# Rescheduling the sync engine's loads of gate vectors, second-layer bias, MoE constants and late-row zeroing in phase A, with a split semaphore

A Trainium2 kernel in raw Bass, reviewed for correctness before it was run.

## The reference

~~~python
import numpy as np
import jax
import jax.numpy as jnp
def _softmax(x, axis=-1):
    return jax.nn.softmax(x, axis=axis)
def _gelu(x):
    return jax.nn.gelu(x, approximate=True)
def _silu(x):
    return jax.nn.silu(x)
def _sigmoid(x):
    return jax.nn.sigmoid(x)
def _layernorm(x, axis=-1, eps=1e-05):
    m = jnp.mean(x, axis=axis, keepdims=True)
    v = jnp.var(x, axis=axis, keepdims=True)
    return (x - m) / jnp.sqrt(v + eps)
def _scatter_add(tgt, idx, src, axis=0):
    return tgt.at[idx].add(src)
def _segment_sum(src, seg, n):
    return jax.ops.segment_sum(src, seg, n)
kernel_name = 'mk_gnn_ffn_d1_gnn_r32_635c2d'
def setup_inputs(seed: int=0):
    np.random.seed(seed)
    _w = jnp.asarray
    def _rec_inputs():
        import jax
        import jax.numpy as jnp
        _gk = jax.random.key(seed)
        x = -8.776e-05 + 1 * jax.random.normal(jax.random.fold_in(_gk, 1), (10000, 512), jnp.float32)
        src = jax.random.randint(jax.random.fold_in(_gk, 2), (5000,), 0, 10000, jnp.int32)
        dst = jax.random.randint(jax.random.fold_in(_gk, 3), (5000,), 0, 10000, jnp.int32)
        _o = jnp.argsort(dst, stable=True)
        src = src[_o]
        dst = dst[_o]
        edge_type_2 = jax.random.randint(jax.random.fold_in(_gk, 12), (5000,), 0, 2, jnp.int32)
        return (x, src, dst, edge_type_2)
    x, src, dst, edge_type_2 = _rec_inputs()
    def _L0_gnn_setup():
        import jax, jax.numpy as jnp
        import numpy as np
        NUM_RELATIONS = 2
        NUM_BASES = 30
        HIDDEN = 512
        N_NODES = 10000
        N_EDGES = 5000
        def rgcn_gate_layer(x, row, col, edge_type, basis, att, gate_w, root, bias):
            H = x.shape[1]
            w = jnp.einsum('rb,bio->rio', att, basis)
            x_j = x[col]
            msgs = []
            for r in range(NUM_RELATIONS):
                gate = jax.nn.sigmoid(x_j @ gate_w[r, :, 0])
                msgs.append(gate[:, None] * x_j @ w[r])
            msg = jnp.where((edge_type == 0)[:, None], msgs[0], msgs[1])
            agg = jax.ops.segment_sum(msg, row, num_segments=x.shape[0])
            return agg + x @ root + bias
        key = jax.random.key(seed)
        ks = jax.random.split(key, 16)
        H, R, B = (HIDDEN, NUM_RELATIONS, NUM_BASES)
        bound = 1.0 / np.sqrt(B * H)
        u = lambda k, shape: jax.random.uniform(k, shape, jnp.float32, -bound, bound)
        inp = {'x': jax.random.normal(ks[0], (N_NODES, H), jnp.float32), 'edge_index': jax.random.randint(ks[1], (2, N_EDGES), 0, N_NODES, jnp.int32), 'edge_type': jax.random.randint(ks[2], (N_EDGES,), 0, R, jnp.int32), 'basis1': u(ks[3], (B, H, H)), 'att1': u(ks[4], (R, B)), 'gate_w1': u(ks[5], (R, H, 1)), 'root1': u(ks[6], (H, H)), 'bias1': u(ks[7], (H,)), 'basis2': u(ks[8], (B, H, H)), 'att2': u(ks[9], (R, B)), 'gate_w2': u(ks[10], (R, H, 1)), 'root2': u(ks[11], (H, H)), 'bias2': u(ks[12], (H,))}
        return inp
    _L0_gnn_all = _L0_gnn_setup()
    _L0_gnn_in = {k: v for k, v in _L0_gnn_all.items() if k in ('basis1', 'att1', 'gate_w1', 'root1', 'bias1', 'basis2', 'att2', 'gate_w2', 'root2', 'bias2')}
    del _L0_gnn_all
    def _L0_ffn_setup():
        import jax, jax.numpy as jnp
        import numpy as np
        B, S, D, F, E, NS, K = (2, 64, 512, 64, 8, 2, 2)
        key = jax.random.key(seed)
        ks = jax.random.split(key, 6)
        scale = 0.02
        def p(k, shape):
            return jax.random.normal(k, shape, jnp.float32) * scale
        return {'x': jax.random.normal(ks[0], (B, S, D), jnp.float32), 'gate_w': p(ks[1], (E, D)), 'gate_b': jnp.zeros((E,), jnp.float32), 'sw1': p(ks[2], (NS, F, D)), 'sb1': jnp.zeros((NS, F), jnp.float32), 'sw2': p(ks[3], (NS, D, F)), 'sb2': jnp.zeros((NS, D), jnp.float32), 'rw1': p(ks[4], (E, F, D)), 'rb1': jnp.zeros((E, F), jnp.float32), 'rw2': p(ks[5], (E, D, F)), 'rb2': jnp.zeros((E, D), jnp.float32)}
    _L0_ffn_all = _L0_ffn_setup()
    _L0_ffn_in = {k: v for k, v in _L0_ffn_all.items() if k in ('gate_w', 'gate_b', 'sw1', 'sb1', 'sw2', 'sb2', 'rw1', 'rb1', 'rw2', 'rb2')}
    del _L0_ffn_all
    return {'x': x, 'src': src, 'dst': dst, 'edge_type_2': edge_type_2, 'L0_gnn_basis1': _L0_gnn_in['basis1'], 'L0_gnn_att1': _L0_gnn_in['att1'], 'L0_gnn_gate_w1': _L0_gnn_in['gate_w1'], 'L0_gnn_root1': _L0_gnn_in['root1'], 'L0_gnn_bias1': _L0_gnn_in['bias1'], 'L0_gnn_basis2': _L0_gnn_in['basis2'], 'L0_gnn_att2': _L0_gnn_in['att2'], 'L0_gnn_gate_w2': _L0_gnn_in['gate_w2'], 'L0_gnn_root2': _L0_gnn_in['root2'], 'L0_gnn_bias2': _L0_gnn_in['bias2'], 'L0_ffn_gate_w': _L0_ffn_in['gate_w'], 'L0_ffn_gate_b': _L0_ffn_in['gate_b'], 'L0_ffn_sw1': _L0_ffn_in['sw1'], 'L0_ffn_sb1': _L0_ffn_in['sb1'], 'L0_ffn_sw2': _L0_ffn_in['sw2'], 'L0_ffn_sb2': _L0_ffn_in['sb2'], 'L0_ffn_rw1': _L0_ffn_in['rw1'], 'L0_ffn_rb1': _L0_ffn_in['rb1'], 'L0_ffn_rw2': _L0_ffn_in['rw2'], 'L0_ffn_rb2': _L0_ffn_in['rb2']}
def reference(x, src, dst, edge_type_2, L0_gnn_basis1, L0_gnn_att1, L0_gnn_gate_w1, L0_gnn_root1, L0_gnn_bias1, L0_gnn_basis2, L0_gnn_att2, L0_gnn_gate_w2, L0_gnn_root2, L0_gnn_bias2, L0_ffn_gate_w, L0_ffn_gate_b, L0_ffn_sw1, L0_ffn_sb1, L0_ffn_sw2, L0_ffn_sb2, L0_ffn_rw1, L0_ffn_rb1, L0_ffn_rw2, L0_ffn_rb2):
    import jax
    import jax.numpy as jnp
    def _L0_gnn_ref(x, edge_index, edge_type, basis1, att1, gate_w1, root1, bias1, basis2, att2, gate_w2, root2, bias2):
        import jax, jax.numpy as jnp
        import numpy as np
        NUM_RELATIONS = 2
        NUM_BASES = 30
        HIDDEN = 512
        N_NODES = 10000
        N_EDGES = 5000
        def rgcn_gate_layer(x, row, col, edge_type, basis, att, gate_w, root, bias):
            H = x.shape[1]
            w = jnp.einsum('rb,bio->rio', att, basis)
            x_j = x[col]
            msgs = []
            for r in range(NUM_RELATIONS):
                gate = jax.nn.sigmoid(x_j @ gate_w[r, :, 0])
                msgs.append(gate[:, None] * x_j @ w[r])
            msg = jnp.where((edge_type == 0)[:, None], msgs[0], msgs[1])
            agg = jax.ops.segment_sum(msg, row, num_segments=x.shape[0])
            return agg + x @ root + bias
        row, col = (edge_index[0], edge_index[1])
        h = jax.nn.relu(rgcn_gate_layer(x, row, col, edge_type, basis1, att1, gate_w1, root1, bias1))
        out = rgcn_gate_layer(h, row, col, edge_type, basis2, att2, gate_w2, root2, bias2)
        return out
    def _L0_ffn_ref(x, gate_w, gate_b, sw1, sb1, sw2, sb2, rw1, rb1, rw2, rb2):
        import jax, jax.numpy as jnp
        import numpy as np
        B, S, D, F, E, NS, K = (2, 64, 512, 64, 8, 2, 2)
        b, s, d = x.shape
        t = x.reshape(-1, d)
        T = t.shape[0]
        hs = jax.nn.gelu(jnp.einsum('td,nfd->ntf', t, sw1) + sb1[:, None, :], approximate=False)
        shared = jnp.einsum('ntf,ndf->td', hs, sw2) + sb2.sum(axis=0)
        logits = t @ gate_w.T + gate_b
        probs = jax.nn.softmax(logits, axis=-1)
        top_v, top_i = jax.lax.top_k(probs, K)
        cw = jnp.zeros_like(probs).at[jnp.arange(T)[:, None], top_i].add(top_v)
        hr = jax.nn.gelu(jnp.einsum('td,efd->etf', t, rw1) + rb1[:, None, :], approximate=False)
        oe = jnp.einsum('etf,edf->etd', hr, rw2) + rb2[:, None, :]
        routed = jnp.einsum('etd,te->td', oe, cw)
        return (shared + routed).reshape(b, s, d)
    edge_index = jnp.stack([src, dst])
    x = x + _L0_gnn_ref(_layernorm(x, axis=-1), edge_index, edge_type_2, L0_gnn_basis1, L0_gnn_att1, L0_gnn_gate_w1, L0_gnn_root1, L0_gnn_bias1, L0_gnn_basis2, L0_gnn_att2, L0_gnn_gate_w2, L0_gnn_root2, L0_gnn_bias2)
    x = x + _L0_ffn_ref(_layernorm(x, axis=-1)[None], L0_ffn_gate_w, L0_ffn_gate_b, L0_ffn_sw1, L0_ffn_sb1, L0_ffn_sw2, L0_ffn_sb2, L0_ffn_rw1, L0_ffn_rb1, L0_ffn_rw2, L0_ffn_rb2)[0]
    return x
_drawn_inputs = setup_inputs
def setup_inputs(seed=0):
    import zlib
    import numpy as np
    out = dict(_drawn_inputs(seed))
    spreads = {'L0_ffn_gate_b': (0.0, 0.59),
     'L0_ffn_sb1': (0.0, 0.676),
     'L0_ffn_sb2': (0.0, 0.1),
     'L0_ffn_rb1': (0.0, 0.8),
     'L0_ffn_rb2': (0.0, 0.281)}
    factors = {'L0_gnn_basis1': 8.0,
     'L0_gnn_att1': 8.0,
     'L0_gnn_gate_w1': 26.628,
     'L0_gnn_root1': 8.0,
     'L0_gnn_bias1': 8.0,
     'L0_gnn_basis2': 8.0,
     'L0_gnn_att2': 8.0,
     'L0_gnn_gate_w2': 38.203,
     'L0_gnn_root2': 7.123,
     'L0_gnn_bias2': 8.0,
     'L0_ffn_rw1': 4.964,
     'L0_ffn_rw2': 4.666}
    for name, (base, spread) in spreads.items():
        noise = np.random.default_rng([zlib.crc32(name.encode()), seed]).standard_normal(out[name].shape)
        drawn = base * np.exp(spread * noise) if base else spread * noise
        out[name] = jnp.asarray(drawn.astype(out[name].dtype))
    for name, factor in factors.items():
        out[name] = (out[name] * factor).astype(out[name].dtype)
    return out
~~~

## The kernel before

This version passed the check below.

Parts that the change does not touch are left out, as marked.

~~~python
import itertools
from contextlib import ExitStack
import concourse.bass as bass
from concourse import mybir
F32 = mybir.dt.float32
F32R = mybir.dt.float32r
I32 = mybir.dt.int32
I16 = mybir.dt.int16
ALU = mybir.AluOpType
ACT = mybir.ActivationFunctionType
AX_X = mybir.AxisListType.X
P = 128
EPS = 1e-5
class Pos:
    def __init__(self, k, i=None, step=0):
        self.k, self.i, self.step = k, i, step
    def __add__(self, n):
        return Pos(self.k + n, self.i, self.step)
    def times(self, a, b=0):
        c = a * self.k + b
        return c if self.i is None else self.i * (a * self.step) + c
    def div(self, n):
# ... lines 23 to 30 left out
def gnn_moe_kernel(nc, x, src, dst, etype, basis, att, gate_w, root, bias,
                   moe_gate_wT, moe_gate_b, w1T, sb1, rb1, w2T, sb2, rb2, out):
    N, H = x.shape
    E = src.shape[0]
    KC = H // P
    QT = 4
    NB = basis[0].shape[0]
    R = att[0].shape[0]
    NE = rb1.shape[0]
    FH = w1T.shape[1]
    FC = FH // P
    NT = N // P + 1
    TAIL = N - P
    NG = NT // 2
    assert N % P and NT == 2 * NG + 1 and NT % 8 == 7
    PW = 2 * P
    NPAIR = (E + R * (PW - 1)) // PW
    ET = 2 * NPAIR
    assert NPAIR % 2 == 1
    ER, EC = 125, E // 125
    ISUB = 120 // NB
    BP = NB * ISUB
    BMAIN = BP // 16 * 16
    CS = P // 4
    EARLY = 28
    TURN_AT, REPEATS_AT, W_SPLIT_AT = 34, 42, [68, 64]
    ROOT2_AT, QUARTERS = 36, 4
    LEADS = {19: -4, 15: -3, 11: -2, 0: -1}
    TRASH = N
    NQ = N // (4 * P) + 1
    QLAST = 3
    LATE, LATE2 = 5, 11
    NA, NC = NT - LATE, NT - LATE2
# ... lines 64 to 66 left out
    SA, SB, SL, SC, SD, SE = "A", "B", "late A", "C", "D", "late C"
    FORMED = [0, 2]
    y1 = nc.dram_tensor("y1", (N + PW, H), F32, kind="Internal").ap()
    z = nc.dram_tensor("z", (N + PW, H), F32, kind="Internal").ap()
    records = nc.dram_tensor("records", (P * ET + P * EC, 2), I32, kind="Internal").ap()
    src_rows = nc.dram_tensor("src_rows", (ET, P), I16, kind="Internal").ap()
    w_dram = [nc.dram_tensor(f"w_dram{l}", (CS // 2, 4, 2 * R * ISUB, H), F32, kind="Internal").ap() for l in range(2)]
    ctx = ExitStack()
    with ctx:
# ... lines 76 to 90 left out
        before = sb("before", [P, P])
        gatew = [sb(f"gatew{l}", [P, R, H]) for l in range(2)]
        bias_b = [sb(f"bias_b{l}", [P, H]) for l in range(2)]
        att_c = sb("att_c", [BP, 2, R])
# ... lines 95 to 165 left out
        yout_at = top[0]
        yout = sb("yout", [P, 2, 2, H])
        xn_at = top[0]
        xn_a = sb("xn_a", [P, 2, H])
        th_a, tl_a = sb("th", [P, 2, H], F32R), sb("tl", [P, 2, H], F32R)
        xe_at = top[0]
        gx = sb("gx", [P, 6, H])
        xn_e = sb("xn_e", [P, 4, H])
        eh_at = top[0]
        eh, el = sb("eh", [P, 2, H], F32R), sb("el", [P, 2, H], F32R)
        same_at = top[0]
        same = sb("same", [P, 2, 2, PW], F32R)
        msg = sb("msg", [P, 4, H])
        stage1, s2 = place("stage1", [P, KC, H], at=xe_at)
        assert s2 <= top[0]
        scratch_at = top[0]
        scratch = sb("scratch", [P, H])
        assert top[0] <= nc.sbuf_usable_end, (top[0], nc.sbuf_usable_end)
        th, tl = (th_a, th_b), (tl_a, tl_b)
        tfull, f1 = place("tfull", [P, KC, QT * P], at=xe_at)
        z0, _ = place("z0", [P, QT, H], at=xe_at)
        cwt, f2 = place("cwt", [P, 2, QT * P], F32R, at=f1)
        lgt0, _ = place("lgt0", [P, QT * P], at=f1 + 4 * QT * P)
        tth0, f12 = place("tth0", [P, KC, QT * P], F32R, at=f2)
        tn, f3 = place("tn", [P, QT, H], at=eh_at)
        zr, f4 = place("zr", [P, 4, QT, H], at=root2_end)
        tth, f5 = place("tth", [P, 2, KC, QT * P], F32R, at=late)
        ttl, f6 = place("ttl", [P, 2, KC, QT * P], F32R, at=xy_at)
        gel, f7 = place("gel", [P, 2, QT * P], at=yout_at)
        gsc, f8 = place("gsc", [P, 2, QT * P], at=f7)
        gth, f9 = place("gth", [P, FC, QT * P], F32R, at=m_at)
        gtl, f10 = place("gtl", [P, FC, QT * P], F32R, at=xn_at)
        lgt, f11 = place("lgt", [P, QT * P], at=f10)
        assert f12 <= eh_at and f3 <= same_at and f4 <= m_at and f5 <= root2_end
        assert f6 <= yout_at and f8 <= xn_at and f9 <= xy_at and f11 <= xe_at
        top[0] = same_at
        gwp = sb("gwp", [P, KC, 32])
        lgs = sb("lgs", [P, QT, NE])
        qbn = sb("qbn", [P, 2, QT, 6])
        qmv = sb("qmv", [P, 2, QT, 2])
        qrstd = sb("qrstd", [P, 2, QT])
        qnmr = sb("qnmr", [P, 2, QT])
        lg = sb("lg", [P, QT, NE])
        lg2 = sb("lg2", [P, QT, NE])
        mx = sb("mx", [P, QT])
        ex = sb("ex", [P, QT, NE])
        sm = sb("sm", [P, QT])
        rc = sb("rc", [P, QT])
        pr = sb("pr", [P, QT, NE])
        mx8 = sb("mx8", [P, QT, 8])
        topv = sb("topv", [P, QT, 8])
        rest = sb("rest", [P, QT, NE])
        cw = sb("cw", [P, QT, NE])
        cwh = sb("cwh", [P, QT, NE], F32R)
        cw3 = sb("cw3", [P, QT, 4, P // 4])
        assert top[0] <= scratch_at, (top[0], scratch_at)
        bank = [ctx.enter_context(nc.psum_tensor(f"bank{i}", [P, 512], F32)) for i in range(8)]
        tpb, outb, wb, cnt = bank[0:2], bank[2:4], bank[4:6], bank[6]
        downb = [*wb, *tpb]
        spreadb = [bank[7], *wb, cnt]
        firstb = [bank[7], cnt, *outb]
        def sem(name):
            return ctx.enter_context(nc.semaphore(name))
        s_edges = sem("edges_loaded")
        s_bias = sem("first_bias_loaded")
        s_small = sem("gates_and_second_bias_loaded")
        s_root = [sem("root1_loaded"), sem("root2_loaded")]
        s_pool = sem("pool_consts")
        s_const = sem("consts_made")
        s_apart = [sem("vector_waited"), sem("gpsimd_waited")]
        s_zero_rows = sem("trash_rows_zeroed")
        s_chain = sem("vector_chain")
        s_rooth = sem("root_hi")
        s_rootl = sem("root_lo")
        s_cnt = sem("relation_counted")
        s_pos = sem("positions_known")
        s_fill = sem("records_filled")
        s_rec = sem("record_scattered")
        s_recl = sem("records_loaded")
        s_slots = sem("slots_unpacked")
        s_turned = sem("src_slots_turned")
        s_row16 = sem("src_rows_evacuated")
        s_srow = sem("src_rows_stored")
        s_srcb = sem("src_rows_broadcast")
        s_same = sem("same_known")
        s_sidx = sem("scatter_rows_known")
        s_xin = [sem(f"tile_pair_loaded{i}") for i in range(4)]
        s_stat = sem("stats_known")
        s_norm = sem("tile_normalised")
        s_tp = sem("transposed")
        s_hi = sem("hi_written")
        s_lo = sem("lo_written")
        s_mm = sem("product_done")
        s_y = sem("y_written")
        s_msg = sem("message_written")
        s_ystore = [sem(f"y_stored{i}") for i in range(2)]
        s_late = sem("late_rows_added")
        s_late2 = [sem(f"late_rows_added{i}") for i in range(5)]
        s_gx = [sem(f"gathered{i}") for i in range(6)]
        s_est = sem("edge_stats_known")
        s_xn = sem("edge_rows_normalised")
        s_gate = sem("gate_logit")
        s_sig = sem("gate_value")
        s_eh = sem("gated_hi")
        s_el = sem("gated_lo")
        s_scat = [sem(f"scattered{j}") for j in range(2)]
        s_bin = [sem(f"basis_loaded{i}") for i in range(2)]
        s_w = sem("w_rows_formed")
        s_wv = sem("w_rows_evacuated")
        s_wst = [sem(f"w_stored{i}") for i in range(2)]
        s_wl = sem("w_loaded")
        s_wh = sem("w_hi")
        s_wlo = sem("w_lo")
        s_bn = sem("tile_moments")
        s_ag = sem("tile_mean_and_variance")
        s_rs = sem("pair_rstd")
        s_ebn = sem("edge_moments")
        s_eag = sem("edge_mean_and_variance")
        s_ers = sem("edge_variance_raised")
        s_erp = sem("edge_rstd")
        s_dup = sem("repeats_counted")
        s_qbn = sem("group_moments")
        s_qag = sem("group_mean_and_variance")
        s_qrs = sem("group_rstd")
        s_rt = sem("router_step")
        s_stw = sem("expert_weights_loaded")
        s_ewh = sem("expert_weights_hi")
        s_ewl = sem("expert_weights_lo")
        s_sm2 = sem("moe_small_loaded")
        s_qs = sem("moe_small_made")
        s_zin = [sem(f"x_loaded{i}") for i in range(4)]
# ... lines 297 to 331 left out
        START = {SA: A0, SB: B0, SL: L0 - NA, SC: C0, SD: D0, SE: E0 - NC}
        NODES_BEFORE = {SA: 0, SL: 0, SC: NT, SE: NT}
        PAIRS_BEFORE = {SB: 0, SD: NPAIR}
        LAYER = {SA: 0, SB: 0, SL: 0, SC: 1, SD: 1, SE: 1}
        LAST = {SA: NA - 1, SC: NC - 1}
        STORES = [[(n // 2 + 1 - i) // 2 for i in range(2)] for n in (NA, NC)]
# ... lines 338 to 373 left out
        def walk(eng, phase, step):
# ... lines 375 to 380 left out
            for t in range(stop, LAST[phase] + 1):
                step(Step(phase, Pos(t)))
        zero_rows = [[(y1, r) for r in range(NA * P, N + PW, P)], [(z, r) for r in range(NC * P, N + PW, P)]]
        LATE_DMAS = (LATE + 1) // 2
        def chunk_end(layer):
# ... lines 386 to 403 left out
        def late2_added(eng):
            for k in range(5):
                eng.wait_ge(s_late2[k], 16 * (len(LATE2_PAIRS[k::4]) if k < 4 else 1))
        LAST_E = len(late2_steps) - 1
        def is_tail(st):
# ... lines 409 to 418 left out
            return QLAST if q.i is None and q.k == NQ - 1 else QT
        def missing(q):
            return q.i is None and q.k >= NQ
        FIRST = 3
        def q_rows(table, q):
            if q.i is None and q.k == NQ - 1:
                return table[N - QLAST * P:N, :].rearrange("(p j) d -> p j d", j=QLAST)
            groups = table[0:QT * P * (NQ - 1), :].rearrange("(q p j) d -> q p j d", p=P, j=QT)
            if q.i is None:
                return groups[q.k]
            return groups[bass.ds(q.times(1), 1)].rearrange("q p j d -> p (q j) d")
        def turn_bank(q, k):
            return firstb[k] if q.i is None and q.k == 0 else tpb[k % 2]
        def turned_hi(q, k):
            return tth0[:, k, :] if q.i is None and q.k == 0 else tth[:, q.mod(2), k, :]
        def out_bank(st):
            return (wb if st.phase == SE else outb)[st.T.mod(2)]
        def logit_rows(q):
            return lgt0 if q.i is None and q.k == 0 else lgt
        def z_added(eng, q):
            if q.i is None and q.k == 0:
                eng.wait_ge(s_zx, 1)
            else:
                wait(eng, s_zadd[q.mod(4)], q.div(4).times(16, 0 if q.mod(4) == 0 else 16))
        block = ctx.enter_context(nc.Block())
        @block.sync
        def _(sp):
            def load_pair(phase, g):
                gg = g + (NG + 1) * LAYER[phase]
                tiles = 1 if g.i is None and g.k == NG else 2
                table = x if phase == SA else y1
                sp.dma_start(xin[:, gg.mod(4), 0:tiles, :], pair_rows(table, g, tiles)).then_inc(s_xin[gg.mod(4)], 16)
            def load_basis(layer, c):
                cg, u = c + CS * layer, c.div(2)
                rows = basis[layer].rearrange("b (s i) o -> (b s) i o", s=ISUB)\
                    .rearrange("p (u j c) o -> c p u j o", j=4, c=2)[c.mod(2)]
                for q in (slice(0, BMAIN), slice(BMAIN, BP)):
                    if u.i is None:
                        source = rows[q, u.k]
                    else:
                        source = rows[q, bass.ds(u.times(1), 1)].rearrange("p u j o -> p (u j) o")
                    sp.dma_start(basis_t[q, cg.mod(2), :, :], source).then_inc(s_bin[cg.mod(2)], 16)
            def store_w(layer, u):
                ug = u + CS // 2 * layer
                wait(sp, s_wv, ug.times(1, 1))
                for j in range(4):
                    if u.i is None:
                        dst_rows = w_dram[layer][u.k, j]
                    else:
                        dst_rows = w_dram[layer][bass.ds(u.times(1), 1), j].rearrange("u m o -> (u m) o")
                    sp.dma_start(dst_rows, wevac[32 * j:32 * j + 2 * R * ISUB, ug.mod(2), :]).then_inc(s_wst[ug.mod(2)], 16)
            def step(st):
                if st.phase == SC and st.t.i is None and st.t.k == 0:
                    scattered(sp, 0)
                    for g in range(4):
                        sp.wait_ge(s_norm, min(NT, 2 * (NG - 3 + g) + 2))
                        load_pair(SC, Pos(g))
                        if g < FORMED[1]:
                            sp.wait_ge(s_w, CS + g + 1)
                            load_basis(1, Pos(g + 2))
                    store_w(1, Pos(0))
                if st.phase == SA and st.t.i is None:
                    since = st.t.k - (ROOT2_AT - 4)
                    if since == 0:
                        sp.dma_start(stage1[:], root[1].rearrange("(k p) o -> p k o", p=P)).then_inc(s_root[1], 16)
                    if since in (2, 4, 6, 8):
                        load_gate((since - 2) // 4, since // 2 % 2)
                    if since == 10:
                        load_bias(1, s_small)
                    if 11 <= since < 11 + len(zero_rows[0]):
                        zero_late_row(0, since - 11)
                    if since == 20:
                        load_moe_small()
                j = st.t.mod(2)
                c = w_step(st)
                if j == 0:
                    more = st.t.i is not None or st.g.k + 4 <= NG
                    if st.phase == SC and st.t.i is None and st.g.k + 4 == NA // 2:
                        sp.wait_ge(s_late, 16 * LATE_DMAS)
                    if more:
                        if st.phase == SA:
                            wait(sp, s_norm, st.n.times(1, 2))
                        else:
                            wait(sp, s_tp, st.T.times(1, 2))
                        load_pair(st.phase, st.g + 4)
                    if (st.t.i is not None or st.t.k > 1):
                        store_pair(st.phase, st.g + (-1))
                if c is not None:
                    if st.t.i is not None or st.t.k < chunk_end(st.layer) - 4:
                        wait(sp, s_w, c.times(1, 1))
                        load_basis(st.layer, st.t.div(2) + (FORMED[st.layer] + 2))
                    if st.t.mod(4) == 3:
                        store_w(st.layer, st.t.div(4) + FORMED[st.layer] // 2)
                if st.t.i is None and st.t.k - chunk_end(st.layer) in (-3, 1):
                    first, last = (0, EARLY) if st.t.k < chunk_end(st.layer) else (EARLY, CS)
                    for i in range(2):
                        sp.wait_ge(s_wst[i], 64 * (CS // 4 * st.layer + last // 4))
                    if st.layer:
                        sp.wait_ge(s_mm, C0)
                    rows = slice(4 * first, 4 * last)
                    sp.dma_start(wrl[rows, :, :].bitcast(F32),
                                 w_dram[st.layer].rearrange("u j (c m) o -> (u j c) m o", c=2)[rows]).then_inc(s_wl, 16)
            def store_pair(phase, g):
                gg = g + (NG + 1) * LAYER[phase]
                tiles = 1 if g.i is None and g.k == NG else 2
                n = g.times(2, tiles + NODES_BEFORE[phase])
                wait(sp, s_y, n)
                table = y1 if phase == SA else z
                assert tiles == 2
                sp.dma_start(pair_rows(table, g, tiles), yout[:, gg.mod(2), 0:tiles, :]).then_inc(s_ystore[gg.mod(2)], 16)
            def zero_late_row(layer, k):
                table, r = zero_rows[layer][k]
                n = min(P, N + PW - r)
                sp.dma_start(table[r:r + n, :], zeros[0:n, :]).then_inc(s_zero_rows, 16)
            def zero_late_rows(layer):
                for k in range(len(zero_rows[layer])):
                    zero_late_row(layer, k)
            def flush_stores(phase):
                store_pair(phase, Pos(LAST[phase] // 2))
            def load_bias(l, done):
                sp.dma_start(bias_b[l][:], bias[l].rearrange("(a d) -> a d", a=1).to_broadcast([P, H])).then_inc(done, 16)
            def load_gate(l, r):
                sp.dma_start(gatew[l][:, r, :], gate_w[l][r].rearrange("d a -> a d").to_broadcast([P, H])).then_inc(s_small, 16)
            def load_moe_small():
                sp.dma_start(gw[:], moe_gate_wT.rearrange("(k p) e -> p k e", p=P)).then_inc(s_sm2, 16)
                sp.dma_start(gbias[:], moe_gate_b.rearrange("(a e) -> a e", a=1).to_broadcast([P, NE])).then_inc(s_sm2, 16)
                sp.dma_start(b1[:, 0:1], sb1.rearrange("n (f a) -> (n f) a", a=1)).then_inc(s_sm2, 16)
                for c in range(1, FC):
                    sp.dma_start(b1[:, c:c + 1], rb1[2 * c - 2:2 * c, :].rearrange("e (f a) -> (e f) a", a=1)).then_inc(s_sm2, 16)
                for i in range(3):
                    sp.dma_start(b2[i * NR2:i * NR2 + NE, :], rb2).then_inc(s_sm2, 16)
                    sp.dma_start(b2[i * NR2 + NE:(i + 1) * NR2, :], sb2).then_inc(s_sm2, 16)
            def load_experts():
                sp.wait_ge(s_mm, D0)
                sp.dma_start(stage_w1[:], w1T.rearrange("(k p) f -> p k f", p=P)).then_inc(s_stw, 16)
                sp.dma_start(stage_w2[:], w2T.rearrange("(c p) d -> p c d", p=P)).then_inc(s_stw, 16)
            load_pair(SA, Pos(0))
            sp.dma_start(stage0[:], root[0].rearrange("(k p) o -> p k o", p=P)).then_inc(s_root[0], 16)
            for t, a in ((e_type, etype), (e_src, src), (e_dst, dst)):
                sp.dma_start(t[:], a.rearrange("(p c) -> p c", p=ER)).then_inc(s_edges, 16)
            load_pair(SA, Pos(1))
            load_bias(0, s_bias)
            for c in range(2):
                load_basis(0, Pos(c))
                load_pair(SA, Pos(2 + c))
            sp.wait_ge(s_const, 1)
            sp.dma_start(records[0:P * ET, :].rearrange("(p t) c -> p t c", p=P), fill_rec[:]).then_inc(s_fill, 16)
            walk(sp, SA, step)
            flush_stores(SA)
            for c in range(2):
                load_basis(1, Pos(c))
            zero_late_rows(1)
            sp.wait_ge(s_sm2, 16 * (2 + FC + 6))
            for r in range(1, 4):
                rows = slice(32 * r, 32 * r + 32)
                for t in (sel[:].bitcast(F32), b2[:], lo_row[:]):
                    sp.dma_start(t[rows], t[0:32]).then_inc(s_sm2, 16)
            walk(sp, SC, step)
            flush_stores(SC)
            load_experts()
            def load_group(q):
                if missing(q):
                    return
                wait(sp, s_ost[q.mod(4)], q.div(4).times(16))
                sp.dma_start(zr[:, q.mod(4), 0:tiles_of(q), :], q_rows(x, q)).then_inc(s_zin[q.mod(4)], 16)
            def store_group(q):
                n = tiles_of(q)
                wait(sp, s_oe, q.times(QT, n))
                if n != QT:
                    sp.wait_ge(s_ost[(q.k - 1) % 4], 16 * ((q.k - 1) // 4 + 1))
                sp.dma_start(q_rows(out, q), zr[:, q.mod(4), 0:n, :]).then_inc(s_ost[q.mod(4)], 16)
            sp.wait_ge(s_mm, E0)
            load_group(Pos(0))
            for g in range(NG - 1, NG + 1):
                sp.wait_ge(s_tp, Step(SE, Pos(2 * (g - 4) + 1)).T.k + 1)
                load_pair(SE, Pos(g))
            scattered(sp, 1)
            sp.dma_start(z0[:], q_rows(z, Pos(0))).then_inc(s_z0, 16)
            for q in range(1, FIRST):
                load_group(Pos(q))
            def group(q):
                if q.i is not None or q.k > 0:
                    store_group(q + (-1))
                load_group(q + FIRST)
            walk_groups(sp, group)
            store_group(Pos(NQ - 1))
            for i in range(4):
                sp.wait_ge(s_ost[i], 16 * (NQ // 4))
        @block.gpsimd
        def _(pool):
            pool.memset(ident[:], 0.0).then_inc(s_pool, 1)
            pool.memset(ones[:], 1.0).then_inc(s_pool, 1)
            for l in range(2):
                for r in range(R):
                    pool.dma_start(att_c[:, l, r:r + 1],
                                   att[l][r].rearrange("(b a) -> b a", a=1).to_broadcast([NB, ISUB])
                                   .rearrange("b (s a) -> b s a", a=1)).then_inc(s_recl, 16)
            pool.memset(zeros[:], 0.0).then_inc(s_pool, 1)
# ... lines 617 to 695 left out
            pool.dma_start(row_src[:],
                           src_rows.rearrange("(a t) p -> a (t p)", a=1).to_broadcast([P, ET * P])).then_inc(s_srcb, 16)
            def gather(pr):
                for e, t in ((pr.e, 2 * pr.u), (pr.e + 1, 2 * pr.u + 1)):
# ... lines 700 to 703 left out
            def scatter(pr):
                if pr.u == 0:
                    if pr.phase == SB:
                        pool.wait_ge(s_sidx, 1)
                    pool.wait_ge(s_zero_rows, 16 * sum(len(zero_rows[l]) for l in range(pr.layer + 1)))
                    for i in range(2):
                        pool.wait_ge(s_ystore[i], stored(i, pr.layer))
# ... lines 711 to 793 left out
        def _(act):
# ... lines 795 to 965 left out
            def group(q):
# ... lines 967 to 982 left out
                if not missing(nxt):
                    q_exp(nxt)
                    q_weights(nxt)
            for i in range(len(late2_steps)):
                if i + 1 < len(late2_steps):
                    hi(late2_steps[i + 1])
                if i == 0:
# ... lines 990 to 1220 left out
        def _(dve):
# ... lines 1222 to 1324 left out
            def edge_gate(pr):
                r = dve.value_load(rel[0:1, pr.u:pr.u + 1], min_val=0, max_val=R - 1)
                for e in (pr.e, pr.e + 1):
# ... lines 1328 to 1330 left out
                    dve.scalar_tensor_tensor(out=scratch[:], in0=xn_e[:, s, :], scalar=1.0,
                                             in1=gatew[pr.layer][:, bass.ds(r, 1), :].rearrange("p r d -> p (r d)"),
                                             op0=ALU.mult, op1=ALU.mult, accum_out=logit[:, s:s + 1]).then_inc(s_gate, 1)
            def edge_lo(pr):
# ... lines 1335 to 1354 left out
                m = slice(512 * (n % FC), 512 * (n % FC) + 512)
                o, i, h = (t[:].rearrange("p k f -> p (k f)")[:, m] for t in (o, i, h))
                dve.tensor_tensor(o, i, h.bitcast(F32), ALU.subtract).then_inc(s_ewl, 1)
            def find_repeats(first, count):
                for t in range(first, first + count):
                    first_row, masked = (t // 2 * PW, ones_lower[:, 0:PW]) if t % 2 else (t * P, lower[:])
                    n = masked.shape[-1]
                    wait(dve, s_dup, t)
                    dve.scalar_tensor_tensor(out=msg[:, 3, 0:n], in0=row_src[:, first_row:first_row + n],
                                             scalar=src_slot[:, t:t + 1], in1=masked, op0=ALU.is_equal, op1=ALU.mult,
                                             accum_out=dups[:, t:t + 1]).then_inc(s_dup, 1)
            def scatter_rows():
                dve.wait_ge(s_dup, ET)
                link(dve.tensor_scalar(keep[:], dups[:], 0.5, None, ALU.is_lt))
                link(dve.tensor_tensor(dups[:], src_slot[:], trash_f[:], ALU.subtract))
                link(dve.tensor_tensor(dups[:], dups[:], keep[:], ALU.mult))
                dve.tensor_tensor(scat_slot[:], dups[:], trash_f[:], ALU.add).then_inc(s_sidx, 1)
            def pair_step(phase, u):
                a1, a2, a3, a4 = (pair_at(phase, u + n) for n in (1, 2, 3, 4))
                if a2:
                    edge_same(a2)
                if a3 and phase == SB:
                    edge_shift(a3)
                if a1:
                    edge_turned_lo(a1)
                if u == 0:
                    nodes = SA if phase == SB else SC
                    y_out(Step(nodes, Pos(LAST[nodes])))
                if a2:
                    edge_lo(a2)
                if a3:
                    edge_gate(a3)
                if a4 and phase == SB:
                    edge_stats(a4)
                if phase == SD and u >= NPAIR - 5:
                    expert_lo(u - (NPAIR - 5))
            def step(st):
                a1, a4, b1_ = (later(st, n) for n in (1, 4, -1))
                lead = lead_in(st)
                if a1:
                    lo(a1)
                if b1_:
                    y_out(b1_)
                if a4 and st.phase == SA:
                    pair_stats(a4)
                elif st.phase == SA:
                    pair_stats(Step(SL, st.t + 4))
                    if st.t.k + 1 == NA:
                        pair_stats(late_steps[-1])
                if st.t.i is None:
                    if st.phase == SA and st.t.k == 1:
                        edge_positions()
                    if st.phase == SA and ROOT2_AT <= st.t.k < ROOT2_AT + QUARTERS:
                        k = st.t.k - ROOT2_AT
                        dve.wait_ge(s_rooth, k + 2)
                        dve.tensor_tensor(root2l[:, k, :], stage1[:, k, :], root2h[:, k, :].bitcast(F32),
                                          ALU.subtract).then_inc(s_rootl, 1)
                    if st.phase == SA and st.t.k == TURN_AT + 1:
                        dve.wait_ge(s_turned, 1)
                        dve.tensor_copy(src_row16[:], bank[7][0:ET, 0:P]).then_inc(s_row16, 1)
                    if st.phase == SA and st.t.k == REPEATS_AT:
                        dve.wait_ge(s_srcb, 16)
                    if st.phase == SA and REPEATS_AT <= st.t.k < REPEATS_AT + ET // 3:
                        find_repeats(3 * (st.t.k - REPEATS_AT), 3)
                    if st.phase == SA and st.t.k == ROOT2_AT + 14:
                        dve.wait_ge(s_small, 16 * (2 * R + 1))
                    if st.phase == SA and st.t.k == REPEATS_AT + ET // 3:
                        scatter_rows()
                    if 0 <= st.t.k - W_SPLIT_AT[st.layer] < R * ISUB // 2:
                        for m in range(2):
                            w_lo(st.layer, 2 * (st.t.k - W_SPLIT_AT[st.layer]) + m)
                if lead:
                    pair_step(*lead)
            for t in range(2):
                pair_stats(Step(SA, Pos(t)))
            count_relation()
            dve.wait_ge(s_rooth, 1)
            dve.tensor_tensor(root1l[:], stage0[:], root1h[:].bitcast(F32), ALU.subtract).then_inc(s_rootl, 1)
            for t in range(2, 4):
                pair_stats(Step(SA, Pos(t)))
            lo(Step(SA, Pos(0)))
            attention_blocks()
            relation_of_pairs()
            walk(dve, SA, step)
            for u in range(NPAIR):
                pair_step(SB, u)
            lo(late_steps[0])
            for st in late_steps:
                if not is_tail(st):
                    lo(Step(SL, st.t + 1))
                y_out(st)
            lo(Step(SC, Pos(0)))
            walk(dve, SC, step)
            for u in range(NPAIR):
                pair_step(SD, u)
            def bias_rows():
                dve.wait_ge(s_sm2, 16 * (2 + FC + 6 + 9))
                link(dve.tensor_copy(b2r[:], b2[:]))
                link(dve.tensor_tensor(b2lo[:], b2[:], b2r[:].bitcast(F32), ALU.subtract))
                link(dve.tensor_tensor(b2lo[:], b2lo[:], b2r[:].bitcast(F32), ALU.subtract))
                link(dve.scalar_tensor_tensor(out=b2r[:], in0=b2lo[:], scalar=lo_row[:, 0:1], in1=b2r[:].bitcast(F32),
                                              op0=ALU.mult, op1=ALU.add))
            def router_tiles():
                scattered(dve, 1)
                dve.memset(topv[:], -1.0)
                dve.memset(gwp[:, :, NE:32], 0.0)
                link(dve.tensor_copy(cw3[:].rearrange("p j r c -> p (j r c)"), zeros[:]))
                dve.tensor_copy(gwp[:, :, 0:NE], gw[:])
                for i in range(2):
                    ins = dve.memset(cw3[:, :, :, i * NR2 + NE:(i + 1) * NR2], 1.0)
                ins.then_inc(s_qs, 1)
                dve.wait_ge(s_qs, 1)
            def q_stats(q, js, done):
                s = q.mod(2)
                for j in js:
                    if j == 0:
                        z_added(dve, q)
                    dve.bn_stats(qbn[:, s, j, :], zr[:, q.mod(4), j, :]).then_inc(s_qbn, 1)
                if done:
                    n = tiles_of(q)
                    wait_apart(dve, s_qbn, q.times(QT, n))
                    for j in range(n):
                        dve.bn_aggr(qmv[:, s, j, :], qbn[:, s, j, :]).then_inc(s_qag, 1)
            def q_lo(q, k):
                n, s = tiles_of(q) * P, q.mod(2)
                wait(dve, s_qth, q.times(KC, k + 1))
                dve.tensor_tensor(ttl[:, s, k, 0:n], tfull[:, k, 0:n], turned_hi(q, k)[:, 0:n].bitcast(F32),
                                  ALU.subtract).then_inc(s_qtl, 1)
            def weigh(q, c):
                n = tiles_of(q) * P
                wait(dve, s_ge, q.times(FC, c + 1))
                if c == 1:
                    wait(dve, s_bc, q.times(1, 1))
                dve.tensor_tensor(gsc[:, (c - 1) % 2, 0:n], gel[:, (5 * q.k + c) % 2, 0:n], spreadb[c - 1][:, 0:n],
                                  ALU.mult).then_inc(s_gs, 1)
            def g_lo(q, c):
                n = tiles_of(q) * P
                wait(dve, s_gh, q.times(FC, c + 1))
                source = gel[:, (5 * q.k) % 2, 0:n] if c == 0 else gsc[:, (c - 1) % 2, 0:n]
                dve.tensor_tensor(gtl[:, c, 0:n], source, gth[:, c, 0:n].bitcast(F32), ALU.subtract).then_inc(s_gl, 1)
            def steps(q, total):
                done = [0]
                def chain(ins, last=False):
                    done[0] += 1
                    ins.then_inc(s_rt, 1)
                    wait_apart(dve, s_rt, q.times(total, done[0]))
                return chain, done
            ROUTER = 14
            def route_a(q, chain):
                n = tiles_of(q)
                wait(dve, s_lgx, q.times(1, 1))
                parts = bank[7][:, 0:n * P].rearrange("p (j k e) -> p j e k", k=KC, e=32)[:, :, 0:NE, :]
                chain(dve.tensor_reduce(lgs[:, 0:n, :], parts, AX_X, ALU.add))
                chain(dve.tensor_tensor(lg[:, 0:n, :], lgs[:, 0:n, :],
                                        gbias[:].rearrange("p (a e) -> p a e", a=1).to_broadcast([P, n, NE]), ALU.add))
                chain(dve.tensor_reduce(mx[:, 0:n], lg[:, 0:n, :], AX_X, ALU.max))
                wait(dve, s_ex, q.times(1))
                dve.tensor_tensor(lg2[:, 0:n, :], lg[:, 0:n, :],
                                  mx[:, 0:n].rearrange("p (j a) -> p j a", a=1).to_broadcast([P, n, NE]),
                                  ALU.subtract).then_inc(s_l2, 1)
            def route_b(q, chain):
# ... lines 1516 to 1519 left out
                chain(dve.tensor_tensor(pr[:, 0:n, :], ex[:, 0:n, :],
                                        rc[:, 0:n].rearrange("p (j a) -> p j a", a=1).to_broadcast([P, n, NE]), ALU.mult))
                for j in range(n):
                    ins = dve.max(mx8[:, j, :], pr[:, j, :])
# ... lines 1524 to 1530 left out
                wait(dve, s_cwt, q.times(1))
                full, high = (t.rearrange("p j (a e) -> p j a e", a=1).to_broadcast([P, n, 4, NE])
                              for t in (cw[:, 0:n, :], cwh[:, 0:n, :].bitcast(F32)))
                chain(dve.tensor_copy(cw3[:, 0:n, :, 0:NE], high))
# ... lines 1535 to 1590 left out
def kernel(**inputs):
# ... lines 1592 to 1606 left out
    for name, a in laid.items():
        a = _np.ascontiguousarray(a)
        arrays["in_" + name] = a
        ap[name] = nc.dram_tensor("in_" + name, a.shape, _mybir.dt.from_np(a.dtype), kind="ExternalInput").ap()
    out = nc.dram_tensor("out", f["x"].shape, _mybir.dt.from_np(f["x"].dtype), kind="ExternalOutput").ap()
# ... lines 1612 to 1619 left out
~~~

## The change

The change spreads small sync-queue DMAs so that they no longer cluster at steps 34 to 52 of phase A, where they compete with tile and basis traffic. The first layer's two gate vectors load at steps 40 and 46, just before the Vector engine needs them. The second layer's gates and bias and the MoE constants move to step 72, and the late-row zeroing moves to steps 62 to 68. A second semaphore, `s_gates2`, lets the Vector engine wait for the second-layer data only when layer two begins.

~~~diff
--- before.py
+++ after.py
@@ -227,9 +227,10 @@
         def sem(name):
             return ctx.enter_context(nc.semaphore(name))
         s_edges = sem("edges_loaded")
         s_bias = sem("first_bias_loaded")
-        s_small = sem("gates_and_second_bias_loaded")
+        s_small = sem("first_gates_loaded")
+        s_gates2 = sem("second_gates_and_bias_loaded")
         s_root = [sem("root1_loaded"), sem("root2_loaded")]
         s_pool = sem("pool_consts")
         s_const = sem("consts_made")
         s_apart = [sem("vector_waited"), sem("gpsimd_waited")]
@@ -480,16 +481,17 @@
                 if st.phase == SA and st.t.i is None:
                     since = st.t.k - (ROOT2_AT - 4)
                     if since == 0:
                         sp.dma_start(stage1[:], root[1].rearrange("(k p) o -> p k o", p=P)).then_inc(s_root[1], 16)
-                    if since in (2, 4, 6, 8):
-                        load_gate((since - 2) // 4, since // 2 % 2)
-                    if since == 10:
-                        load_bias(1, s_small)
-                    if 11 <= since < 11 + len(zero_rows[0]):
-                        zero_late_row(0, since - 11)
-                    if since == 20:
+                    if since in (8, 14):
+                        load_gate(0, since // 8)
+                    if st.t.k == 72:
+                        for r in range(R):
+                            load_gate(1, r)
+                        load_bias(1, s_gates2)
                         load_moe_small()
+                    if 62 <= st.t.k < 62 + len(zero_rows[0]):
+                        zero_late_row(0, st.t.k - 62)
                 j = st.t.mod(2)
                 c = w_step(st)
                 if j == 0:
                     more = st.t.i is not None or st.g.k + 4 <= NG
@@ -537,9 +539,10 @@
                 store_pair(phase, Pos(LAST[phase] // 2))
             def load_bias(l, done):
                 sp.dma_start(bias_b[l][:], bias[l].rearrange("(a d) -> a d", a=1).to_broadcast([P, H])).then_inc(done, 16)
             def load_gate(l, r):
-                sp.dma_start(gatew[l][:, r, :], gate_w[l][r].rearrange("d a -> a d").to_broadcast([P, H])).then_inc(s_small, 16)
+                sp.dma_start(gatew[l][:, r, :], gate_w[l][r].rearrange("d a -> a d").to_broadcast([P, H]))\
+                    .then_inc((s_small, s_gates2)[l], 16)
             def load_moe_small():
                 sp.dma_start(gw[:], moe_gate_wT.rearrange("(k p) e -> p k e", p=P)).then_inc(s_sm2, 16)
                 sp.dma_start(gbias[:], moe_gate_b.rearrange("(a e) -> a e", a=1).to_broadcast([P, NE])).then_inc(s_sm2, 16)
                 sp.dma_start(b1[:, 0:1], sb1.rearrange("n (f a) -> (n f) a", a=1)).then_inc(s_sm2, 16)
@@ -1416,9 +1419,9 @@
                         dve.wait_ge(s_srcb, 16)
                     if st.phase == SA and REPEATS_AT <= st.t.k < REPEATS_AT + ET // 3:
                         find_repeats(3 * (st.t.k - REPEATS_AT), 3)
                     if st.phase == SA and st.t.k == ROOT2_AT + 14:
-                        dve.wait_ge(s_small, 16 * (2 * R + 1))
+                        dve.wait_ge(s_small, 16 * R)
                     if st.phase == SA and st.t.k == REPEATS_AT + ET // 3:
                         scatter_rows()
                     if 0 <= st.t.k - W_SPLIT_AT[st.layer] < R * ISUB // 2:
                         for m in range(2):
@@ -1442,8 +1445,9 @@
             for st in late_steps:
                 if not is_tail(st):
                     lo(Step(SL, st.t + 1))
                 y_out(st)
+            dve.wait_ge(s_gates2, 16 * (R + 1))
             lo(Step(SC, Pos(0)))
             walk(dve, SC, step)
             for u in range(NPAIR):
                 pair_step(SD, u)
~~~

## The check

The check is the build for the chip, then a run in the instruction-level simulator with its race detector on. The run must end, and the outputs must be finite and agree with the reference within bounds. The ways it can end:

A. it passes
B. a data race: two accesses to the same memory (SBUF, PSUM or DRAM) that nothing orders, a PSUM bank conflict among them
C. a semaphore race: a wait that different increments can meet, or an increment or clear that is not ordered with a wait and can change what the wait sees
D. deadlock or hang: instructions wait on each other for ever, whether the build finds the cycle, the simulator stops, or the run times out
E. NaN or inf turns up in an output or on the way
F. wrong values: finite, but they differ from the reference by more than the check allows
G. a read of memory that was never written or still holds another tile's data, or an access out of bounds
H. the build refuses the kernel: no space, an operand or instruction that the hardware rules do not allow, or a check of the builder such as low-precision accumulation
I. the chip stops the program with an error

## The review, before the run

Constants: N=10000, P=128, R=2, NT=79, NA=74, NPAIR=21, ET=42, ROOT2_AT=36. Hence `since = t - 32`, and phase A has steps 0 to 73.

**First-layer gates (least trusted).** The new code is `if since in (8, 14): load_gate(0, since // 8)`. At t=40 the argument is 8//8 = 1. At t=46 it is 14//8 = 1. Both calls are `load_gate(0, 1)`, and no call to `load_gate(0, 0)` remains. The old formula `since // 2 % 2` over 2, 4, 6, 8 gave 1, 0, 1, 0 and covered both relations in both layers.

Two things follow.

1. Two DMAs write the same bytes, `gatew[0][:, 1, :]`, from the sync queue. Each increments `s_small` by 16. The only visible wait on `s_small` is the Vector engine's at t = ROOT2_AT+14 = 50, after both issues. Between t=40 and t=46 the sync engine waits on `s_norm`, `s_y`, `s_w` and `s_wv`. None of these is a wait on `s_small`, the first gate DMA's own semaphore. The Trainium skill's page on DMA bandwidth and descriptors says that two DMAs on one queue start in order but their writes do not finish in order, and that only the completion semaphore orders them. This is a write after write with no wait on the first load's semaphore between the two, even though the data are equal. The kernel treats this case as needing a wait elsewhere. In `store_group` the last group (rows 9616 to 9999) overlaps group 18 (rows 9216 to 9727), and the code first does `sp.wait_ge(s_ost[(q.k - 1) % 4], ...)`.

2. `gatew[0][:, 0, :]` is never written. `edge_gate` reads `gatew[pr.layer][:, bass.ds(r, 1), :]` with r from `rel`. Relation 0 covers about half the edges, so the pairs of that relation multiply by NaN fill. `accum_out=logit` becomes NaN, and so do the gate, the messages and y1.

The wait `dve.wait_ge(s_small, 16 * R)` asks for 32 and the two duplicate loads supply 32. It passes without hanging and hides the missing row.

**Order of the failures.** The second write is issued at t=46. The gate reads sit behind the Vector engine's wait at t=50 and belong to the edge pairs. A happens-before race detector therefore meets the overlapping writes first. If it accepts same-queue writes as ordered, or only compares accesses in flight together, the NaN read is next.

**Second-layer data.** `load_gate(1, 0)`, `load_gate(1, 1)` and `load_bias(1, s_gates2)` give 48 on `s_gates2`. The Vector engine waits `16 * (R + 1)` = 48 before `lo(Step(SC, Pos(0)))`. The visible layer-1 gate readers, in SD pair steps, come after it. SB and SL steps use layer 0. Here `range(R)` covers both relations. Safe.

**MoE constants.** `load_moe_small` still runs once, at t=72. The `s_sm2` totals are unchanged, and the sync engine's wait for `16 * (2 + FC + 6)` follows phase A. Safe.

**Late-row zeroing.** Rows 9472 to 10255 in steps of 128 make 7 DMAs, now at t=62 to 68. `scatter` waits for the full `s_zero_rows` count before its first pair. Phase-A stores end at row 9471, so there is no overlap. Safe.

**Static steps.** Steps 40, 46, 62 to 68 and 72 need `st.t.i is None`. `walk` ends with a static tail, and older triggers at t=32 onward already relied on it. Step 72 is at most LAST[SA]=73. Safe.

**Deadlock.** The sync engine issues the `s_gates2` loads without any new wait, so the Vector engine's new wait is met. One extra semaphore is a small addition.

**Shapes and dtypes.** Every moved DMA keeps its access patterns. No PSUM bank or numerics change.

Chances: A 2%, B 56%, C 2%, D 1%, E 21%, F 2%, G 15%, H 1%, I 0%.

Forecast: B

## The result

The version read memory that it had not written, or went out of bounds.

~~~text
RuntimeError: Attempt to read data for sbuf tensor gatew0_52 (id: 9) accessed memory that's uninitialized
~~~

## The repair

A later version passed the same check. Against the failing version:

~~~diff
--- before.py
+++ after.py
@@ -477,19 +477,19 @@
                         if g < FORMED[1]:
                             sp.wait_ge(s_w, CS + g + 1)
                             load_basis(1, Pos(g + 2))
                     store_w(1, Pos(0))
                 if st.phase == SA and st.t.i is None:
                     since = st.t.k - (ROOT2_AT - 4)
                     if since == 0:
                         sp.dma_start(stage1[:], root[1].rearrange("(k p) o -> p k o", p=P)).then_inc(s_root[1], 16)
                     if since in (8, 14):
-                        load_gate(0, since // 8)
+                        load_gate(0, (since - 8) // 6)
                     if st.t.k == 72:
                         for r in range(R):
                             load_gate(1, r)
                         load_bias(1, s_gates2)
                         load_moe_small()
                     if 62 <= st.t.k < 62 + len(zero_rows[0]):
                         zero_late_row(0, st.t.k - 62)
                 j = st.t.mod(2)
                 c = w_step(st)
~~~

## Why

**The fault.** The first layer's gate loads were rewritten as `if since in (8, 14): load_gate(0, since // 8)`. The second argument of `load_gate` is the relation r, and it selects the destination `gatew[l][:, r, :]`.

`since` is `st.t.k - (ROOT2_AT - 4)` with `ROOT2_AT` = 36, so it is t - 32. The two trips are these:

- t = 40: `since` is 8, and 8 // 8 = 1.
- t = 46: `since` is 14, and 14 // 8 = 1.

Both calls load relation 1. The old expression, `load_gate((since - 2) // 4, since // 2 % 2)` over 2, 4, 6, 8, gave (0, 1), (0, 0), (1, 1), (1, 0) and reached every row once. After the change no printed call gives (0, 0), so `gatew[0][:, 0, :]` has no writer.

**Why nothing stops earlier.** Each of the two loads still adds 16 to `s_small`. The Vector engine's `dve.wait_ge(s_small, 16 * R)` asks for 32 and gets 32. The semaphore counts completed loads and does not record which row each filled, so the wait passes.

**How the message arises.** `edge_gate` loads r with `dve.value_load(rel[0:1, pr.u:pr.u + 1], min_val=0, max_val=R - 1)` and reads `gatew[pr.layer][:, bass.ds(r, 1), :]`. The edge types are drawn from 0 and 1, so some pairs have relation 0. In layer one such a pair reads the unwritten half of `gatew0`. The simulator stops there, and the message names that tensor: "Attempt to read data for sbuf tensor gatew0_52 (id: 9) accessed memory that's uninitialized".

**The repair.** Its single changed line is `load_gate(0, (since - 8) // 6)`. It gives (8 - 8) // 6 = 0 at t = 40 and (14 - 8) // 6 = 1 at t = 46. Each relation of layer one is loaded once, so the 32 increments on `s_small` now stand for two different rows. This cures the fault: the missing data really arrive before the reads. It also removes the double write of row 1.

The rest of the change is untouched in the version that passed: the `s_gates2` semaphore and its wait for `16 * (R + 1)`, the loads at step 72 and the zeroing from step 62. These had nothing to do with the failure.

**What the evidence does not settle.** The message does not give the edge pair or the partition of the first bad read. For the two writes of `gatew[0][:, 1, :]` no race was reported, though the Vector engine's wait for 32 on `s_small` stands before the read that failed, so both loads had completed by then. The read error was the first report, and it does not say what the detector took to order those writes. No run of a version with row 0 written and row 1 written twice is shown.

## On a chip

Yes, it would do harm: no load fills row 0 of the first layer's gates, so relation-0 messages would be gated with whatever bytes SBUF held, and the node rows that receive them would be wrong unless those bytes happened to be the right ones. No wait in the printed code would stop it, so it need not show as an error. This rests on the code alone; no chip run is shown.

## The review in hindsight

The review named the cause exactly: both calls reduce to `load_gate(0, 1)`, row 0 is never written, `edge_gate` reads it, and the count of 32 hides the gap. It nevertheless chose B and gave G 15%.

The step that went wrong is "A happens-before race detector therefore meets the overlapping writes first." That assumed the detector flags two equal writes from one queue, six steps apart. No tool message supported it, and the `store_group` wait cited for it shows only that the kernel's code orders one such overlap. The review named one possible way out itself ("If it accepts same-queue writes as ordered") and then bet against it.

A second slip was to follow the read as "multiply by NaN fill", which moved 21% to E. A row with no writer is first of all a read of unwritten memory, and the simulator refused that read before any NaN could spread.

The code separated the two findings. The missing writer holds under every timing, since no printed call produces (0, 0). The race depended on how the checker treats one queue.

## What to carry to other kernels

When a trigger step is retimed and a buffer index is derived from the step number, evaluate the index at every trigger value and check that the results cover all rows exactly once. A semaphore total that still adds up proves only the number of loads: here a duplicate load of row 1 supplied the count for the missing row 0. When one slip causes both a duplicate write and an unwritten row, and the two writes are ordered, give more weight to the unwritten row that is certainly read, since that failure does not depend on timing.
